# A change to a kernel

A Trainium2 kernel in Tile. Each change is traced through the code before it is run; then its result is given, and at the end why.

## The inputs

From the reference program:

~~~python
kernel_name = 'mk_macaron_d1_jaxref_r8_ae8249'
_drawn_inputs = setup_inputs
def setup_inputs(seed: int=0):
    np.random.seed(seed)
    _w = jnp.asarray
    def _L0_attn_setup():
        import jax, jax.numpy as jnp
        import numpy as np
        B, L, H, U = (4, 512, 128, 128)
        key = jax.random.key(seed)
        k0, k1, k2, k3 = jax.random.split(key, 4)
        inputs = jax.random.normal(k0, (B, L, H), dtype=jnp.float32)
        W_rkv = jax.random.normal(k1, (H, 3 * U), dtype=jnp.float32) / np.sqrt(H)
        b_rkv = jnp.zeros((3 * U,), dtype=jnp.float32)
        W_o = jax.random.normal(k2, (U, H), dtype=jnp.float32) / np.sqrt(U)
        b_o = jnp.zeros((H,), dtype=jnp.float32)
        r_min, r_max = (0.9, 0.999)
        u = jax.random.uniform(k3, (U,), dtype=jnp.float32)
        nu_log = jnp.log(-0.5 * jnp.log(u * (r_max ** 2 - r_min ** 2) + r_min ** 2))
        gamma_log = jnp.zeros((U,), dtype=jnp.float32)
        return {'inputs': inputs, 'W_rkv': W_rkv, 'b_rkv': b_rkv, 'W_o': W_o, 'b_o': b_o, 'nu_log': nu_log, 'gamma_log': gamma_log}
    _L0_attn_in = _L0_attn_setup()
    def _L0_ffn_setup():
        import jax, jax.numpy as jnp
        import numpy as np
        EPS = 1e-06
        N_EXPERTS = 8
        def _rms_norm(x, scale, eps=EPS):
            mean_sq = jnp.mean(x.astype(jnp.float32) ** 2, axis=-1, keepdims=True)
            s = scale.astype(jnp.float32) * jax.lax.rsqrt(mean_sq + eps)
            return x * s.astype(x.dtype)
        def _dist2(x, y):
            nx = jnp.sum(x ** 2, axis=-1)[..., :, None]
            ny = jnp.sum(y ** 2, axis=-1)[..., None, :]
            return nx + ny - 2.0 * (x @ y.T)
        key = jax.random.key(seed)
        ks = jax.random.split(key, 5)
        dim, hidden, E = (128, 256, N_EXPERTS)
        x = jax.random.normal(ks[0], (4, 256, dim), dtype=jnp.float32)
        scale = jnp.ones((dim,), dtype=jnp.float32)
        centroids = jax.random.normal(ks[1], (E, dim), dtype=jnp.float32)
        up_w = jax.random.normal(ks[2], (E, dim, hidden * 2), dtype=jnp.float32) * dim ** (-0.5)
        down_w = jax.random.normal(ks[3], (E, hidden, dim), dtype=jnp.float32) * hidden ** (-0.5)
        return {'x': x, 'scale': scale, 'centroids': centroids, 'up_w': up_w, 'down_w': down_w}
    _L0_ffn_in = _L0_ffn_setup()
    _d = {'L0_attn_inputs': _L0_attn_in['inputs'], 'L0_attn_W_rkv': _L0_attn_in['W_rkv'], 'L0_attn_b_rkv': _L0_attn_in['b_rkv'], 'L0_attn_W_o': _L0_attn_in['W_o'], 'L0_attn_b_o': _L0_attn_in['b_o'], 'L0_attn_nu_log': _L0_attn_in['nu_log'], 'L0_attn_gamma_log': _L0_attn_in['gamma_log'], 'L0_ffn_scale': _L0_ffn_in['scale'], 'L0_ffn_centroids': _L0_ffn_in['centroids'], 'L0_ffn_up_w': _L0_ffn_in['up_w'], 'L0_ffn_down_w': _L0_ffn_in['down_w']}
    _x0 = _d['L0_attn_inputs']
    _d['L0_attn_inputs'] = jax.random.normal(jax.random.fold_in(jax.random.key(seed), 1), (8, 512, 128), dtype=_x0.dtype)
    del _x0
    return _d
def setup_inputs(seed=0):
    import zlib
    import numpy as np
    out = dict(_drawn_inputs(seed))
    spreads = {'L0_attn_b_rkv': (0.0, 0.1),
     'L0_attn_b_o': (0.0, 0.1),
     'L0_attn_gamma_log': (0.0, 2.0),
     'L0_ffn_scale': (1.0, 0.2)}
    factors = {}
    for name, (base, spread) in spreads.items():
        noise = np.random.default_rng([zlib.crc32(name.encode()), seed]).standard_normal(out[name].shape)
        drawn = base * np.exp(spread * noise) if base else spread * noise
        out[name] = jnp.asarray(drawn.astype(out[name].dtype))
    for name, factor in factors.items():
        out[name] = (out[name] * factor).astype(out[name].dtype)
    return out
~~~

## The kernel

This version passes the check below.

~~~python
from contextlib import ExitStack
import concourse.bass as bass
import concourse.tile as tile
from concourse import mybir
from concourse._compat import with_exitstack
from concourse.bass import ts
from concourse.masks import make_identity
F32 = mybir.dt.float32
BF16 = mybir.dt.bfloat16
AF = mybir.ActivationFunctionType
ALU = mybir.AluOpType
AX = mybir.AxisListType
@with_exitstack
def kernel_body(
    ctx: ExitStack,
    tc: tile.TileContext,
    x_in: bass.AP,
    w_rkv: bass.AP,
    b_rkv: bass.AP,
    w_o: bass.AP,
    b_o: bass.AP,
    nu_log: bass.AP,
    gamma_log: bass.AP,
    ffn_scale: bass.AP,
    centroids: bass.AP,
    up_w: bass.AP,
    down_w: bass.AP,
    out: bass.AP,
):
    nc = tc.nc
    B, L, D = x_in.shape
    E, _, H2 = up_w.shape
    H = H2 // 2
    P = 128
    NT = L // P
    NHC = H // P
    assert D == P and L == 512 and w_rkv.shape[1] == 3 * P and w_o.shape[0] == P
    const = ctx.enter_context(tc.tile_pool(name="const", bufs=1))
    xpool = ctx.enter_context(tc.tile_pool(name="xpool", bufs=1))
    stat = ctx.enter_context(tc.tile_pool(name="stat", bufs=3))
    work = ctx.enter_context(tc.tile_pool(name="work", bufs=2))
    hid = ctx.enter_context(tc.tile_pool(name="hid", bufs=4))
    ps_up = ctx.enter_context(tc.tile_pool(name="ps_up", bufs=2, space=bass.MemoryType.PSUM))
    ps_acc = ctx.enter_context(tc.tile_pool(name="ps_acc", bufs=1, space=bass.MemoryType.PSUM))
    ps_mask = ctx.enter_context(tc.tile_pool(name="ps_mask", bufs=1, space=bass.MemoryType.PSUM))
    ps_side = ctx.enter_context(tc.tile_pool(name="ps_side", bufs=2, space=bass.MemoryType.PSUM))
    xb = [xpool.tile([P, NT, D], F32, tag=f"x{b}", name=f"x_{b}") for b in range(B)]
    def load_x(b: int):
        nc.sync.dma_start(out=xb[b], in_=x_in[b].rearrange("(t p) d -> p t d", p=P))
    load_x(0)
    NROW = E + 6
    rows = const.tile([NROW, P], F32, tag="rows", name="rows")
    nc.scalar.dma_start(out=rows[0:E, :], in_=centroids)
    for j, v in enumerate((ffn_scale, nu_log, gamma_log)):
        nc.scalar.dma_start(out=rows[E + j : E + j + 1, :], in_=v.unsqueeze(0))
    nc.scalar.dma_start(out=rows[E + 3 : E + 6, :], in_=b_rkv.rearrange("(j p) -> j p", p=P))
    up_sb = const.tile([P, E, H2], F32, tag="up_sb", name="up_sb")
    down_sb = const.tile([P, E, NHC, D], F32, tag="down_sb", name="down_sb")
    wrkv_sb = const.tile([P, 3 * P], F32, tag="wrkv_sb", name="wrkv_sb")
    wo_sb = const.tile([P, D], F32, tag="wo_sb", name="wo_sb")
    bo_sb = const.tile([P, D], F32, tag="bo_sb", name="bo_sb")
    for e in range(E):
        nc.sync.dma_start(out=up_sb[:, e, :], in_=up_w[e])
        nc.sync.dma_start(
            out=down_sb[:, e, :, :], in_=down_w[e].rearrange("(c p) d -> p c d", p=P)
        )
        if e == 1:
            load_x(1)
    nc.sync.dma_start(out=wrkv_sb, in_=w_rkv)
    nc.sync.dma_start(out=wo_sb, in_=w_o)
    nc.sync.dma_start(out=bo_sb, in_=b_o.partition_broadcast(P))
    for b in range(2, B):
        load_x(b)
    ident = const.tile([P, P], F32, tag="ident", name="ident")
    make_identity(nc, ident)
    ident_bf = const.tile([P, P], BF16, tag="ident_bf", name="ident_bf")
    nc.vector.tensor_copy(ident_bf, ident)
    ones = const.tile([P, P], F32, tag="ones", name="ones")
    nc.gpsimd.memset(ones, 1.0)
    sel = const.tile([E, E, P], BF16, tag="sel", name="sel")
    nc.vector.tensor_copy(sel, ident_bf[:E, :E].unsqueeze(2).to_broadcast([E, E, P]))
    desc = const.tile([P, NT, E], F32, tag="desc", name="desc")
    for e in range(E):
        nc.gpsimd.memset(desc[:, :, e : e + 1], float(E - e))
    mhalf = const.tile([P, NT], F32, tag="mhalf", name="mhalf")
    nc.gpsimd.memset(mhalf, -0.5)
    ps_rows = ps_side.tile([P, L], F32, tag="side", name="ps_rows")
    nc.tensor.transpose(ps_rows[:, :NROW], rows, ident[:NROW, :NROW])
    cols = const.tile([P, NROW], F32, tag="cols", name="cols")
    nc.vector.tensor_copy(cols, ps_rows[:, :NROW])
    scale_c = cols[:, E : E + 1]
    br_c, bk_c, bv_c = (cols[:, E + 3 + j : E + 4 + j] for j in range(3))
    c2 = const.tile([P, E], F32, tag="c2", name="c2")
    nc.vector.tensor_scalar_mul(c2, cols[:, :E], 2.0)
    csq = const.tile([P, E], F32, tag="csq", name="csq")
    nc.vector.tensor_mul(csq, cols[:, :E], cols[:, :E])
    ps_ny = ps_side.tile([P, L], F32, tag="side", name="ps_ny")
    nc.tensor.matmul(ps_ny[:, :E], ones, csq, start=True, stop=True)
    ny = const.tile([P, E], F32, tag="ny", name="ny")
    nc.vector.tensor_copy(ny, ps_ny[:, :E])
    neg_br = const.tile([P, 1], F32, tag="neg_br", name="neg_br")
    nc.vector.tensor_scalar_mul(neg_br, br_c, -1.0)
    nu = const.tile([P, 1], F32, tag="nu", name="nu")
    nc.scalar.activation(nu, cols[:, E + 1 : E + 2], AF.Exp)
    lam = const.tile([P, 1], F32, tag="lam", name="lam")
    nc.scalar.activation(lam, nu, AF.Exp, scale=-1.0)
    gam = const.tile([P, 1], F32, tag="gam", name="gam")
    nc.scalar.activation(gam, cols[:, E + 1 : E + 2], AF.Exp, bias=cols[:, E + 2 : E + 3])
    nc.vector.tensor_scalar_add(gam, gam, -1.0)
    lam_l = const.tile([P, L], F32, tag="lam_l", name="lam_l")
    nc.vector.tensor_copy(lam_l, lam.to_broadcast([P, L]))
    def norm_stats(x, n):
        bn = stat.tile([P, NT, nc.vector.BN_STATS_DIM], F32, tag="bn", name=f"bn_{n}")
        mv = stat.tile([P, NT, nc.vector.BN_AGGR_DIM], F32, tag="mv", name=f"mv_{n}")
        for t in range(NT):
            nc.vector.bn_stats(bn[:, t, :], x[:, t, :])
            nc.vector.bn_aggr(mv[:, t, :], bn[:, t, :])
        rstd = stat.tile([P, NT], F32, tag="rstd", name=f"rstd_{n}")
        nc.vector.tensor_scalar_add(rstd, mv[:, :, 1], 1e-5)
        nc.gpsimd.tensor_tensor(rstd, rstd, mhalf, ALU.pow)
        return mv, rstd
    def normalize(x, mv, rstd, n):
        xl = work.tile([P, NT, D], F32, tag="xl", name=f"xl_{n}")
        for t in range(NT):
            nc.vector.tensor_scalar(
                xl[:, t, :], x[:, t, :], mv[:, t, 0:1], rstd[:, t : t + 1],
                ALU.subtract, ALU.mult,
            )
        return xl
    def transposed(x, n):
        ps = ps_side.tile([P, L], F32, tag="side", name=f"ps_t_{n}")
        for t in range(NT):
            nc.tensor.transpose(ps[:, ts(t, P)], x[:, t, :], ident)
        return ps
    prepared = {}
    skip = {}
    acc = {}
    def prepare(i: int):
        b = i % B
        x = xb[b]
        mv, rstd = norm_stats(x, f"f{i}")
        yield
        rms = stat.tile([P, NT], F32, tag="rms", name=f"rms_{i}")
        nc.vector.tensor_mul(rms, rstd, rstd)
        nc.vector.tensor_mul(rms, rms, mv[:, :, 1])
        nc.vector.tensor_scalar_add(rms, rms, 1e-6)
        nc.gpsimd.tensor_tensor(rms, rms, mhalf, ALU.pow)
        xl = normalize(x, mv, rstd, f"f{i}")
        yield
        xs = work.tile([P, NT, D], F32, tag="xs", name=f"xs_{i}", bufs=3)
        nc.vector.scalar_tensor_tensor(xs, xl, 0.5, x, ALU.mult, ALU.add)
        skip[i] = xs
        for t in range(NT):
            nc.vector.tensor_scalar_mul(xl[:, t, :], xl[:, t, :], rms[:, t : t + 1])
        yield
        ps = transposed(xl, f"f{i}")
        xnT = work.tile([P, L], F32, tag="xnT", name=f"xnT_{i}")
        nc.scalar.activation(xnT, ps, AF.Copy, scale=scale_c)
        yield
        ps_d = ps_side.tile([P, L], F32, tag="side", name=f"ps_d_{i}")
        for t in range(NT):
            nc.tensor.matmul(ps_d[:, ts(t, E)], xnT[:, ts(t, P)], c2, start=True, stop=True)
        near = stat.tile([P, NT, E], F32, tag="near", name=f"near_{i}")
        nc.vector.tensor_tensor(
            near,
            ps_d[:, : NT * E].rearrange("p (t e) -> p t e", e=E),
            ny.unsqueeze(1).to_broadcast([P, NT, E]),
            ALU.subtract,
        )
        yield
        best = stat.tile([P, NT], F32, tag="best", name=f"best_{i}")
        nc.vector.tensor_reduce(best, near, AX.X, ALU.max)
        nc.vector.tensor_tensor(
            near, near, best.unsqueeze(2).to_broadcast([P, NT, E]), ALU.is_equal
        )
        nc.vector.tensor_mul(near, near, desc)
        first = stat.tile([P, NT], F32, tag="first", name=f"first_{i}")
        nc.vector.tensor_reduce(first, near, AX.X, ALU.max)
        onehot = stat.tile([P, NT, E], BF16, tag="onehot", name=f"onehot_{i}")
        nc.vector.tensor_tensor(
            onehot, desc, first.unsqueeze(2).to_broadcast([P, NT, E]), ALU.is_equal
        )
        yield
        ps_m = ps_side.tile([P, L], BF16, tag="side", name=f"ps_m_{i}")
        for t in range(NT):
            nc.tensor.transpose(ps_m[:E, ts(t, P)], onehot[:, t, :], ident_bf)
        maskT = work.tile([E, L], BF16, tag="maskT", name=f"maskT_{i}")
        nc.scalar.copy(maskT, ps_m[:E, :])
        prepared[i] = xnT, maskT
    def finish(i: int):
        b = i % B
        yT = work.tile([P, L], F32, tag="yT", name=f"yT_{i}")
        nc.scalar.copy(yT, acc.pop(i))
        yield
        ps = ps_side.tile([P, L], F32, tag="side", name=f"ps_y_{i}")
        for t in range(NT):
            nc.tensor.transpose(ps[:, ts(t, P)], yT[:, ts(t, P)], ident)
        nc.vector.scalar_tensor_tensor(
            xb[b], ps.rearrange("p (t d) -> p t d", d=D), 0.5, skip.pop(i), ALU.mult, ALU.add
        )
        if i >= B:
            nc.sync.dma_start(out=out[b].rearrange("(t p) d -> p t d", p=P), in_=xb[b])
    def attention(b: int):
        x = xb[b]
        mv, rstd = norm_stats(x, f"a{b}")
        yield
        xl = normalize(x, mv, rstd, f"a{b}")
        nc.gpsimd.tensor_tensor(
            x, x, bo_sb.unsqueeze(1).to_broadcast([P, NT, D]), ALU.add
        )
        yield
        xlT = work.tile([P, L], F32, tag="xlT", name=f"xlT_{b}")
        nc.scalar.copy(xlT, transposed(xl, f"a{b}"))
        yield
        def project(j: int):
            ps = ps_side.tile([P, L], F32, tag="side", name=f"ps_rkv_{b}_{j}")
            nc.tensor.matmul(ps, wrkv_sb[:, ts(j, P)], xlT, start=True, stop=True)
            return ps
        kT = work.tile([P, L], F32, tag="kT", name=f"kT_{b}")
        nc.scalar.activation(kT, project(1), AF.Exp, bias=bk_c)
        er = work.tile([P, L], F32, tag="er", name=f"er_{b}")
        nc.scalar.activation(er, project(0), AF.Exp, bias=neg_br, scale=-1.0)
        yield
        kv = work.tile([P, L], F32, tag="kv", name=f"kv_{b}")
        nc.vector.scalar_tensor_tensor(kv, project(2), bv_c, kT, ALU.add, ALU.mult)
        yield
        den = work.tile([P, L], F32, tag="den", name=f"den_{b}")
        nc.vector.tensor_tensor_scan(den, lam_l, kT, 0.0, ALU.mult, ALU.add)
        yield
        nc.vector.scalar_tensor_tensor(den, kT, gam, den, ALU.mult, ALU.add)
        nc.vector.tensor_scalar_add(den, den, 1e-6)
        yield
        nc.vector.scalar_tensor_tensor(den, er, 1.0, den, ALU.add, ALU.mult)
        yield
        for q in range(NT):
            nc.vector.reciprocal(den[:, ts(q, P)], den[:, ts(q, P)])
            yield
        num = work.tile([P, L], F32, tag="num", name=f"num_{b}")
        nc.vector.tensor_tensor_scan(num, lam_l, kv, 0.0, ALU.mult, ALU.add)
        yield
        nc.vector.scalar_tensor_tensor(num, kv, gam, num, ALU.mult, ALU.add)
        nc.vector.tensor_mul(num, num, den)
        yield
        ps = ps_side.tile([P, L], F32, tag="side", name=f"ps_o_{b}")
        for t in range(NT):
            nc.tensor.matmul(
                ps[:, ts(t, P)], num[:, ts(t, P)], wo_sb, start=True, stop=True
            )
        nc.vector.tensor_add(x, ps.rearrange("p (t d) -> p t d", d=D), x)
    def beside(i: int):
        if i > 0:
            yield from finish(i - 1)
            yield
        if i + 1 < 2 * B:
            yield from prepare(i + 1)
            yield
        if 0 < i <= B:
            yield from attention(i - 1)
    def expert_up(i: int, e: int, side):
        xnT, maskT = prepared[i]
        ps_b = ps_mask.tile([P, L], F32, tag="mask", name=f"ps_b_{i}_{e}")
        nc.tensor.matmul(ps_b, sel[:, e, :], maskT, start=True, stop=True)
        xe = work.tile([P, L], F32, tag="xe", name=f"xe_{i}_{e}")
        nc.vector.tensor_mul(xe, ps_b, xnT)
        hs = []
        for c in range(NHC):
            ps_g = ps_up.tile([P, L], F32, tag="g", name=f"ps_g_{i}_{e}_{c}")
            nc.tensor.matmul(
                ps_g, up_sb[:, e, H + c * P : H + (c + 1) * P], xe, start=True, stop=True
            )
            ps_a = ps_up.tile([P, L], F32, tag="a", name=f"ps_a_{i}_{e}_{c}")
            nc.tensor.matmul(ps_a, up_sb[:, e, ts(c, P)], xe, start=True, stop=True)
            h = hid.tile([P, L], F32, tag="h", name=f"h_{i}_{e}_{c}")
            nc.scalar.activation(h, ps_g, AF.Silu)
            nc.vector.tensor_mul(h, ps_a, h)
            hs.append(h)
            next(side, None)
        return hs
    def expert_down(i: int, e: int, hs):
        if e == 0:
            acc[i] = ps_acc.tile([P, L], F32, tag="acc", name=f"acc_{i}")
        for c in range(NHC):
            nc.tensor.matmul(
                acc[i], down_sb[:, e, c, :], hs[c],
                start=(e == 0 and c == 0), stop=(e == E - 1 and c == NHC - 1),
            )
    for _ in prepare(0):
        pass
    pending = None
    side = iter(())
    for i in range(2 * B):
        for e in range(E):
            hs = expert_up(i, e, side)
            if pending is not None:
                expert_down(*pending)
                if pending[0] < i:
                    side = beside(i)
            elif i == 0 and e == 0:
                side = beside(0)
            pending = (i, e, hs)
            next(side, None)
        for _ in side:
            pass
        side = iter(())
    expert_down(*pending)
    for _ in finish(2 * B - 1):
        pass
_INS = [
    'L0_attn_inputs', 'L0_attn_W_rkv', 'L0_attn_b_rkv', 'L0_attn_W_o', 'L0_attn_b_o',
    'L0_attn_nu_log', 'L0_attn_gamma_log', 'L0_ffn_scale', 'L0_ffn_centroids',
    'L0_ffn_up_w', 'L0_ffn_down_w',
]
_OUTS = [((8, 512, 128), 'float32')]
def kernel(**inputs):
    import numpy as _np
    import concourse.bacc as _bacc
    import concourse.tile as _tile
    from concourse import mybir as _mybir
    from concourse.bass_utils import run_bass_kernel_spmd as _run
    nc = _bacc.Bacc("TRN2", target_bir_lowering=False, num_devices=1)
    arrays, args = {}, []
    for name in _INS:
        a = _np.ascontiguousarray(inputs[name])
        arrays[f"in_{name}_dram"] = a
        args.append(nc.dram_tensor(f"in_{name}_dram", a.shape, _mybir.dt.from_np(a.dtype), kind="ExternalInput").ap())
    for i, (shape, dtype) in enumerate(_OUTS):
        dt = _mybir.dt.from_np(_np.dtype(dtype))
        args.append(nc.dram_tensor(f"out_{i}_dram", shape, dt, kind="ExternalOutput").ap())
    with _tile.TileContext(nc) as tc:
        kernel_body(tc, *args)
    r = _run(nc, [arrays], core_ids=[0])
    got = tuple(r.results[0][f"out_{i}_dram"] for i in range(len(_OUTS)))
    return got[0]
~~~

## The check

Each version is built for the chip and then run in the instruction-level simulator with its race detector on. The run must end, and the outputs must be finite and agree with the reference within bounds. A version can fail by a data race, a semaphore race, a deadlock, NaN or inf, wrong values, a read of memory that it has not written, or a refusal by the build. The simulator fills memory that was never written with NaN and refuses most reads of bytes that still belong to an earlier tile. Tile gives a tile its slot at its first write; tiles of one tag take their slots in the order in which the code first writes them, while other ready work may be reordered; a deadlock over slots is found when the kernel is built.

## Change 1, to the kernel above

~~~diff
--- before.py
+++ after.py
@@ -3,13 +3,16 @@
 import concourse.tile as tile
 from concourse import mybir
 from concourse._compat import with_exitstack
-from concourse.bass import ts
+from concourse.bass import ds, ts
 from concourse.masks import make_identity
 F32 = mybir.dt.float32
+F16 = mybir.dt.float16
 BF16 = mybir.dt.bfloat16
+I32 = mybir.dt.int32
 AF = mybir.ActivationFunctionType
 ALU = mybir.AluOpType
 AX = mybir.AxisListType
+PE = mybir.EngineType.PE
 @with_exitstack
 def kernel_body(
     ctx: ExitStack,
@@ -34,16 +37,21 @@
     P = 128
     NT = L // P
     NHC = H // P
-    assert D == P and L == 512 and w_rkv.shape[1] == 3 * P and w_o.shape[0] == P
+    GROUPS = ((0, 1, 2), (3, 4, 5, 6, 7))
+    TMAX = max(len(blocks) for blocks in GROUPS) * NT
+    JMAX = TMAX + E - 1
+    W = H2 + NHC * D
+    assert D == P and L == 512 and w_rkv.shape[1] == 3 * P and w_o.shape[0] == P and B == 8
+    assert TMAX * P // 2 <= 2048 and (TMAX + 1) * E <= 512
     const = ctx.enter_context(tc.tile_pool(name="const", bufs=1))
     xpool = ctx.enter_context(tc.tile_pool(name="xpool", bufs=1))
     stat = ctx.enter_context(tc.tile_pool(name="stat", bufs=3))
-    work = ctx.enter_context(tc.tile_pool(name="work", bufs=2))
-    hid = ctx.enter_context(tc.tile_pool(name="hid", bufs=4))
-    ps_up = ctx.enter_context(tc.tile_pool(name="ps_up", bufs=2, space=bass.MemoryType.PSUM))
-    ps_acc = ctx.enter_context(tc.tile_pool(name="ps_acc", bufs=1, space=bass.MemoryType.PSUM))
-    ps_mask = ctx.enter_context(tc.tile_pool(name="ps_mask", bufs=1, space=bass.MemoryType.PSUM))
-    ps_side = ctx.enter_context(tc.tile_pool(name="ps_side", bufs=2, space=bass.MemoryType.PSUM))
+    route_p = ctx.enter_context(tc.tile_pool(name="route", bufs=2))
+    work = ctx.enter_context(tc.tile_pool(name="work", bufs=3))
+    exp_p = ctx.enter_context(tc.tile_pool(name="exp", bufs=2))
+    dram = ctx.enter_context(tc.tile_pool(name="dram", bufs=1, space=bass.MemoryType.DRAM))
+    ps_t = ctx.enter_context(tc.tile_pool(name="ps_t", bufs=1, space=bass.MemoryType.PSUM))
+    ps_side = ctx.enter_context(tc.tile_pool(name="ps_side", bufs=3, space=bass.MemoryType.PSUM))
     xb = [xpool.tile([P, NT, D], F32, tag=f"x{b}", name=f"x_{b}") for b in range(B)]
     def load_x(b: int):
         nc.sync.dma_start(out=xb[b], in_=x_in[b].rearrange("(t p) d -> p t d", p=P))
@@ -54,50 +62,77 @@
     for j, v in enumerate((ffn_scale, nu_log, gamma_log)):
         nc.scalar.dma_start(out=rows[E + j : E + j + 1, :], in_=v.unsqueeze(0))
     nc.scalar.dma_start(out=rows[E + 3 : E + 6, :], in_=b_rkv.rearrange("(j p) -> j p", p=P))
-    up_sb = const.tile([P, E, H2], F32, tag="up_sb", name="up_sb")
-    down_sb = const.tile([P, E, NHC, D], F32, tag="down_sb", name="down_sb")
+    for b in range(1, B):
+        load_x(b)
+    wsb = const.tile([P, E * W], F32, tag="wsb", name="wsb")
     wrkv_sb = const.tile([P, 3 * P], F32, tag="wrkv_sb", name="wrkv_sb")
     wo_sb = const.tile([P, D], F32, tag="wo_sb", name="wo_sb")
     bo_sb = const.tile([P, D], F32, tag="bo_sb", name="bo_sb")
     for e in range(E):
-        nc.sync.dma_start(out=up_sb[:, e, :], in_=up_w[e])
+        nc.sync.dma_start(out=wsb[:, e * W : e * W + H2], in_=up_w[e])
         nc.sync.dma_start(
-            out=down_sb[:, e, :, :], in_=down_w[e].rearrange("(c p) d -> p c d", p=P)
-        )
-        if e == 1:
-            load_x(1)
+            out=wsb[:, e * W + H2 : (e + 1) * W].rearrange("p (c d) -> p c d", d=D),
+            in_=down_w[e].rearrange("(c p) d -> p c d", p=P),
+        )
     nc.sync.dma_start(out=wrkv_sb, in_=w_rkv)
     nc.sync.dma_start(out=wo_sb, in_=w_o)
     nc.sync.dma_start(out=bo_sb, in_=b_o.partition_broadcast(P))
-    for b in range(2, B):
-        load_x(b)
     ident = const.tile([P, P], F32, tag="ident", name="ident")
     make_identity(nc, ident)
-    ident_bf = const.tile([P, P], BF16, tag="ident_bf", name="ident_bf")
-    nc.vector.tensor_copy(ident_bf, ident)
     ones = const.tile([P, P], F32, tag="ones", name="ones")
     nc.gpsimd.memset(ones, 1.0)
-    sel = const.tile([E, E, P], BF16, tag="sel", name="sel")
-    nc.vector.tensor_copy(sel, ident_bf[:E, :E].unsqueeze(2).to_broadcast([E, E, P]))
-    desc = const.tile([P, NT, E], F32, tag="desc", name="desc")
+    ones_bf = const.tile([P, P], BF16, tag="ones_bf", name="ones_bf")
+    nc.gpsimd.memset(ones_bf, 1.0)
+    tri_f = const.tile([P, P], F32, tag="tri_f", name="tri_f")
+    nc.gpsimd.memset(tri_f, -1.0)
+    nc.gpsimd.affine_select(
+        out=tri_f, in_=tri_f, pattern=[[-1, P]], compare_op=ALU.is_ge, fill=0.0,
+        base=0, channel_multiplier=1,
+    )
+    tri = const.tile([P, P], BF16, tag="tri", name="tri")
+    nc.vector.tensor_copy(tri, tri_f)
+    desc = const.tile([P, TMAX, E], F32, tag="desc", name="desc")
     for e in range(E):
         nc.gpsimd.memset(desc[:, :, e : e + 1], float(E - e))
-    mhalf = const.tile([P, NT], F32, tag="mhalf", name="mhalf")
+    mhalf = const.tile([P, 2 * NT], F32, tag="mhalf", name="mhalf")
     nc.gpsimd.memset(mhalf, -0.5)
+    carries = []
+    for g, blocks in enumerate(GROUPS):
+        carry = const.tile([P, E, len(blocks) * NT], BF16, tag=f"carry{g}", name=f"carry{g}")
+        nc.gpsimd.memset(carry, 1.0)
+        nc.gpsimd.memset(carry[:, :, 0:1], 0.0)
+        carries.append(carry)
+    def iota(name, shape, pattern, base=0, mult=0, dtype=F32):
+        raw = const.tile(shape, I32, tag=f"{name}_i", name=f"{name}_i")
+        nc.gpsimd.iota(raw, pattern=pattern, base=base, channel_multiplier=mult)
+        t = const.tile(shape, dtype, tag=name, name=name)
+        nc.vector.tensor_copy(t, raw)
+        return t
+    col = iota("col", [P, P], [[1, P]], dtype=F16)
+    jrow = iota("jrow", [P, JMAX], [[1, JMAX]])
+    jrow128 = iota("jrow128", [1, JMAX], [[P, JMAX]])
+    tids = [
+        iota(f"tid{g}", [P, len(blocks) * NT], [[P, len(blocks) * NT]],
+             base=-len(blocks) * L // 2, mult=1, dtype=F16)
+        for g, blocks in enumerate(GROUPS)
+    ]
     ps_rows = ps_side.tile([P, L], F32, tag="side", name="ps_rows")
     nc.tensor.transpose(ps_rows[:, :NROW], rows, ident[:NROW, :NROW])
     cols = const.tile([P, NROW], F32, tag="cols", name="cols")
     nc.vector.tensor_copy(cols, ps_rows[:, :NROW])
     scale_c = cols[:, E : E + 1]
     br_c, bk_c, bv_c = (cols[:, E + 3 + j : E + 4 + j] for j in range(3))
-    c2 = const.tile([P, E], F32, tag="c2", name="c2")
-    nc.vector.tensor_scalar_mul(c2, cols[:, :E], 2.0)
-    csq = const.tile([P, E], F32, tag="csq", name="csq")
-    nc.vector.tensor_mul(csq, cols[:, :E], cols[:, :E])
+    c2 = const.tile([P, 2, E], F32, tag="c2", name="c2")
+    nc.vector.tensor_scalar(c2[:, 0, :], cols[:, :E], scale_c, 2.0, ALU.mult, ALU.mult)
+    nc.vector.tensor_mul(c2[:, 1, :], cols[:, :E], cols[:, :E])
     ps_ny = ps_side.tile([P, L], F32, tag="side", name="ps_ny")
-    nc.tensor.matmul(ps_ny[:, :E], ones, csq, start=True, stop=True)
-    ny = const.tile([P, E], F32, tag="ny", name="ny")
-    nc.vector.tensor_copy(ny, ps_ny[:, :E])
+    nc.tensor.matmul(
+        ps_ny[:, : 2 * E], ones, c2.rearrange("p a e -> p (a e)"), start=True, stop=True
+    )
+    ny = const.tile([P, 2, E], F32, tag="ny", name="ny")
+    nc.vector.tensor_copy(ny.rearrange("p a e -> p (a e)"), ps_ny[:, : 2 * E])
+    cw = const.tile([P, E], F32, tag="cw", name="cw")
+    nc.vector.scalar_tensor_tensor(cw, ny[:, 0, :], -1.0 / D, c2[:, 0, :], ALU.mult, ALU.add)
     neg_br = const.tile([P, 1], F32, tag="neg_br", name="neg_br")
     nc.vector.tensor_scalar_mul(neg_br, br_c, -1.0)
     nu = const.tile([P, 1], F32, tag="nu", name="nu")
@@ -109,108 +144,308 @@
     nc.vector.tensor_scalar_add(gam, gam, -1.0)
     lam_l = const.tile([P, L], F32, tag="lam_l", name="lam_l")
     nc.vector.tensor_copy(lam_l, lam.to_broadcast([P, L]))
-    def norm_stats(x, n):
+    def moments(b: int, n: str):
+        mv = stat.tile([P, NT, nc.vector.BN_AGGR_DIM], F32, tag="mv", name=f"mv_{n}")
         bn = stat.tile([P, NT, nc.vector.BN_STATS_DIM], F32, tag="bn", name=f"bn_{n}")
-        mv = stat.tile([P, NT, nc.vector.BN_AGGR_DIM], F32, tag="mv", name=f"mv_{n}")
-        for t in range(NT):
-            nc.vector.bn_stats(bn[:, t, :], x[:, t, :])
+        for t in range(NT):
+            nc.vector.bn_stats(bn[:, t, :], xb[b][:, t, :])
+        for t in range(NT):
             nc.vector.bn_aggr(mv[:, t, :], bn[:, t, :])
-        rstd = stat.tile([P, NT], F32, tag="rstd", name=f"rstd_{n}")
+        return mv
+    def transposed(ps, x):
+        for t in range(NT):
+            nc.tensor.transpose(ps[:, ts(t, P)], x[:, t, :], ident)
+    skip = {}
+    norms = {}
+    tables = {}
+    routed = {}
+    results = {}
+    def prepare(f: int, g: int, i: int):
+        b = GROUPS[g][i]
+        n = f"{f}_{b}"
+        T = len(GROUPS[g]) * NT
+        if i == 0:
+            near = route_p.tile([P, TMAX, E], F32, tag="near", name=f"near_{f}_{g}")
+            xn_d = dram.tile([T * P, D], F32, tag=f"xn_d{f}_{g}", name=f"xn_d_{f}_{g}")
+            tables[f, g] = near, xn_d
+        near, xn_d = tables[f, g]
+        mv = moments(b, f"f{n}")
+        rs = stat.tile([P, 2, NT], F32, tag="rs", name=f"rs_{n}", bufs=4)
+        nc.vector.tensor_scalar_add(rs[:, 0, :], mv[:, :, 1], 1e-5)
+        nc.vector.tensor_scalar(
+            rs[:, 1, :], mv[:, :, 1], 1.0 + 1e-6, 1e-11, ALU.mult, ALU.add
+        )
+        nc.gpsimd.tensor_tensor(
+            rs.rearrange("p a t -> p (a t)"), rs.rearrange("p a t -> p (a t)"), mhalf, ALU.pow
+        )
+        ps = ps_side.tile([P, L], F32, tag="side", name=f"ps_x_{n}")
+        transposed(ps, xb[b])
+        yield
+        xT = work.tile([P, L], F32, tag="xT", name=f"xT_{n}")
+        nc.scalar.copy(xT, ps)
+        yield
+        rstd, s = rs[:, 0, :], rs[:, 1, :]
+        nms = stat.tile([P, NT], F32, tag="nms", name=f"nms_{n}")
+        nc.vector.scalar_tensor_tensor(nms, mv[:, :, 0], -1.0, s, ALU.mult, ALU.mult)
+        ra = stat.tile([P, 2, NT], F32, tag="ra", name=f"ra_{n}")
+        nc.vector.tensor_scalar(ra[:, 0, :], rstd, 0.5, 1.0, ALU.mult, ALU.add)
+        nc.vector.scalar_tensor_tensor(
+            ra[:, 1, :], mv[:, :, 0], -0.5, rstd, ALU.mult, ALU.mult
+        )
+        ps_d = ps_side.tile([P, L], F32, tag="side", name=f"ps_d_{n}")
+        for t in range(NT):
+            nc.tensor.matmul(ps_d[:, ts(t, E)], xT[:, ts(t, P)], cw, start=True, stop=True)
+        xn = work.tile([P, NT, D], F32, tag="xn", name=f"xn_{n}")
+        for t in range(NT):
+            nc.scalar.activation(
+                xn[:, t, :], xb[b][:, t, :], AF.Identity,
+                bias=nms[:, t : t + 1], scale=s[:, t : t + 1],
+            )
+        nc.sync.dma_start(
+            out=xn_d[i * L : (i + 1) * L, :].rearrange("(t p) d -> p t d", p=P), in_=xn
+        )
+        yield
+        nc.vector.tensor_tensor(
+            near[:, ts(i, NT), :], ps_d[:, : NT * E].rearrange("p (t e) -> p t e", e=E),
+            s.unsqueeze(2).to_broadcast([P, NT, E]), ALU.mult,
+        )
+        xs = xpool.tile([P, NT, D], F32, tag=f"xs{b}", name=f"xs_{n}")
+        skip[b] = xs
+        for t in range(NT):
+            nc.vector.tensor_scalar(
+                xs[:, t, :], xb[b][:, t, :], ra[:, 0, t : t + 1], ra[:, 1, t : t + 1],
+                ALU.mult, ALU.add,
+            )
+        yield
+    def route(f: int, g: int):
+        n = f"{f}_{g}"
+        NBG = len(GROUPS[g])
+        T = NBG * NT
+        J = T + E - 1
+        ET = E * T
+        near, xn_d = tables[f, g]
+        near = near[:, :T, :]
+        nc.vector.tensor_tensor(
+            near, near, ny[:, 1, :].unsqueeze(1).to_broadcast([P, T, E]), ALU.subtract
+        )
+        best = stat.tile([P, TMAX], F32, tag="best", name=f"best_{n}")
+        best = best[:, :T]
+        nc.vector.tensor_reduce(best, near, AX.X, ALU.max)
+        nc.vector.tensor_tensor(
+            near, near, best.unsqueeze(2).to_broadcast([P, T, E]), ALU.is_equal
+        )
+        nc.vector.tensor_mul(near, near, desc[:, :T, :])
+        nc.vector.tensor_reduce(best, near, AX.X, ALU.max)
+        onehot = route_p.tile([P, E, T], BF16, tag=f"onehot{T}", name=f"onehot_{n}", bufs=1)
+        nc.vector.tensor_tensor(
+            onehot.rearrange("p e t -> p t e"), desc[:, :T, :],
+            best.unsqueeze(2).to_broadcast([P, T, E]), ALU.is_equal,
+        )
+        yield
+        oh = onehot.rearrange("p e t -> p (e t)")
+        cum = route_p.tile([P, E, T], BF16, tag=f"cum{T}", name=f"cum_{n}", bufs=1)
+        nc.vector.tensor_tensor_scan(
+            cum.rearrange("p e t -> p (e t)"), carries[g].rearrange("p e t -> p (e t)"), oh, 0.0,
+            ALU.mult, ALU.add,
+        )
+        ps_r = ps_side.tile([P, L], F32, tag="side", name=f"ps_r_{n}")
+        nc.tensor.matmul(ps_r[:, ET : ET + E], ones_bf, cum[:, :, T - 1], start=True, stop=True)
+        nc.tensor.matmul(ps_r[:, :ET], tri, oh, start=True, stop=False)
+        nc.tensor.matmul(
+            ps_r[:, :ET], ones_bf, cum.rearrange("p e t -> p (e t)"), start=False, stop=True
+        )
+        yield
+        full = route_p.tile([P, E], I32, tag="full", name=f"full_{n}")
+        nc.vector.tensor_scalar_add(full, ps_r[:, ET : ET + E], float(P - 1))
+        nc.vector.tensor_single_scalar(full, full, -P, ALU.bitwise_and)
+        own = route_p.tile([P, E], F32, tag="own", name=f"own_{n}")
+        nc.vector.tensor_copy(own, full)
+        end = route_p.tile([P, E], F32, tag="end", name=f"end_{n}")
+        nc.vector.tensor_tensor_scan(end, ones[:, :E], own, 0.0, ALU.mult, ALU.add)
+        base = route_p.tile([P, E], F32, tag="base", name=f"base_{n}")
+        nc.vector.tensor_sub(base, end, own)
+        slot = route_p.tile([P, E, TMAX], F32, tag="slot", name=f"slot_{n}")
+        slot = slot[:, :, :T]
+        nc.vector.tensor_tensor(
+            slot, ps_r[:, :ET].rearrange("p (e t) -> p e t", t=T),
+            base.unsqueeze(2).to_broadcast([P, E, T]), ALU.add,
+        )
+        nc.vector.tensor_mul(slot, slot, onehot)
+        pos = route_p.tile([P, TMAX], F32, tag="pos", name=f"pos_{n}")
+        pos = pos[:, :T]
+        nc.vector.tensor_reduce(pos, slot.rearrange("p e t -> p t e"), AX.X, ALU.add)
+        posi = route_p.tile([P, 3, TMAX], I32, tag="posi", name=f"posi_{n}", bufs=3)
+        nc.vector.tensor_copy(posi[:, 0, :T], pos)
+        nc.vector.tensor_single_scalar(
+            posi[:, 1, :T], posi[:, 0, :T], P - 1, ALU.bitwise_and
+        )
+        nc.vector.tensor_single_scalar(
+            posi[:, 2, :T], posi[:, 0, :T], 7, ALU.logical_shift_right
+        )
+        lohi = route_p.tile([P, 2, TMAX], F32, tag="lohi", name=f"lohi_{n}")
+        nc.vector.tensor_copy(lohi[:, :, :T], posi[:, 1:3, :T])
+        yield
+        trow = route_p.tile([P, TMAX, JMAX], F16, tag="trow", name=f"trow_{n}")
+        trow = trow[:, :T, :J]
+        nc.vector.tensor_tensor(
+            trow, lohi[:, 1, :T].unsqueeze(2).to_broadcast([P, T, J]),
+            jrow[:, :J].unsqueeze(1).to_broadcast([P, T, J]), ALU.is_equal,
+        )
+        nc.vector.tensor_tensor(
+            trow, trow, tids[g].unsqueeze(2).to_broadcast([P, T, J]), ALU.mult
+        )
+        ps_i = ps_side.tile([P, L], F32, tag="side", name=f"ps_i_{n}")
+        for t in range(T):
+            srow = route_p.tile([P, P], F16, tag="srow", name=f"srow_{n}_{t}", bufs=4)
+            nc.vector.tensor_scalar(srow, col, lohi[:, 0, t : t + 1], None, ALU.is_equal)
+            nc.tensor.matmul(
+                ps_i[:, :J], srow, trow[:, t, :], start=(t == 0), stop=(t == T - 1)
+            )
+            if t == T // 2 - 1:
+                yield
+        inv = route_p.tile([P, JMAX], I32, tag="inv", name=f"inv_{n}", bufs=2)
+        nc.vector.tensor_scalar_add(inv[:, :J], ps_i[:, :J], float(T * P // 2))
+        late = route_p.tile([1, JMAX, E], F32, tag="late", name=f"late_{n}")
+        late = late[:, :J, :]
+        nc.vector.tensor_tensor(
+            late, jrow128[:, :J].unsqueeze(2).to_broadcast([1, J, E]),
+            end[0:1, :].unsqueeze(1).to_broadcast([1, J, E]), ALU.is_ge,
+        )
+        ex = route_p.tile([1, JMAX], F32, tag="ex", name=f"ex_{n}")
+        nc.vector.tensor_reduce(ex[:, :J], late, AX.X, ALU.add)
+        place = route_p.tile([1, JMAX + 1], I32, tag="place", name=f"place_{n}", bufs=2)
+        nc.vector.tensor_scalar(
+            place[:, :J], ex[:, :J], float(E - 1), float(W), ALU.min, ALU.mult
+        )
+        routed[f, g] = xn_d, inv, place, posi
+        yield
+    pairs = [
+        (f, g, tiles)
+        for f in range(2) for g, blocks in enumerate(GROUPS)
+        for J in [len(blocks) * NT + E - 1]
+        for tiles in [list(range(j, min(j + 2, J))) for j in range(0, J, 2)]
+    ]
+    wdown = [wsb[:, H2 + c * D :] for c in range(NHC)]
+    xgs, xgTs, sgs, hTs, places = {}, {}, {}, {}, {}
+    gathered = [0]
+    def gather(limit: int):
+        while gathered[0] < min(limit, len(pairs)) and pairs[gathered[0]][:2] in routed:
+            f, g, tiles = pairs[gathered[0]]
+            xn_d, inv, _, _ = routed[f, g]
+            xg = xgs[gathered[0]] = exp_p.tile(
+                [P, 2, D], F32, tag="xg", name=f"xg_{gathered[0]}", bufs=6
+            )
+            for i, j in enumerate(tiles):
+                nc.gpsimd.indirect_dma_start(
+                    out=xg[:, i, :], out_offset=None, in_=xn_d[:, :],
+                    in_offset=bass.IndirectOffsetOnAxis(ap=inv[:, j : j + 1], axis=0),
+                )
+            gathered[0] += 1
+    def features_first(k: int):
+        xg = xgs.pop(k)
+        n = len(pairs[k][2])
+        ps_x = ps_t.tile([P, 2 * P], F32, tag="x", name=f"ps_xg_{k}")
+        for i in range(n):
+            nc.tensor.transpose(ps_x[:, ts(i, P)], xg[:, i, :], ident)
+        xgT = xgTs[k] = exp_p.tile([P, 2 * P], F32, tag="xgT", name=f"xgT_{k}")
+        nc.scalar.activation(xgT[:, : n * P], ps_x[:, : n * P], AF.Copy, scale=scale_c)
+    def load_places(k: int):
+        f, g, tiles = pairs[k]
+        if tiles[0] == 0:
+            J = len(GROUPS[g]) * NT + E - 1
+            _, vals = nc.values_load_multi_w_load_instructions(
+                routed[f, g][2][0:1, :J], engines=(PE,), min_val=0, max_val=(E - 1) * W,
+                skip_runtime_bounds_check_because="clamped to the last expert above",
+            )
+            places[f, g] = vals
+    def up(k: int):
+        load_places(k)
+        f, g, tiles = pairs[k]
+        n = len(tiles)
+        xgT = xgTs.pop(k)
+        hp = ps_t.tile([P, 2, H2], F32, tag="h", name=f"ps_h_{k}")
+        for i, j in enumerate(tiles):
+            nc.tensor.matmul(
+                hp[:, i, :], xgT[:, ts(i, P)], wsb[:, ds(places[f, g][j], H2)],
+                start=True, stop=True,
+            )
+        sg = sgs[k] = exp_p.tile([P, 2, H], F32, tag="sg", name=f"sg_{k}")
+        nc.scalar.activation(sg[:, :n, :], hp[:, :n, H:], AF.Silu)
+        nc.vector.tensor_mul(sg[:, :n, :], hp[:, :n, :H], sg[:, :n, :])
+    def hidden_first(k: int):
+        sg = sgs.pop(k)
+        n = len(pairs[k][2])
+        ps_hT = ps_t.tile([P, L], F32, tag="hT", name=f"ps_hT_{k}")
+        for i in range(n):
+            for c in range(NHC):
+                nc.tensor.transpose(ps_hT[:, ts(i * NHC + c, P)], sg[:, i, ts(c, P)], ident)
+        hT = hTs[k] = exp_p.tile([P, 2 * NHC * P], F32, tag="hT", name=f"hT_{k}")
+        nc.scalar.copy(hT[:, : n * NHC * P], ps_hT[:, : n * NHC * P])
+    def down(k: int):
+        f, g, tiles = pairs[k]
+        n = len(tiles)
+        if tiles[0] == 0:
+            rows_y = (len(GROUPS[g]) * NT + E - 1) * P
+            results[f, g] = dram.tile([rows_y, D], F32, tag=f"y_d{f}_{g}", name=f"y_d_{f}_{g}")
+        hT = hTs.pop(k)
+        ps_y = ps_t.tile([P, 2 * D], F32, tag="y", name=f"ps_y_{k}")
+        for i, j in enumerate(tiles):
+            for c in range(NHC):
+                nc.tensor.matmul(
+                    ps_y[:, ts(i, D)], hT[:, ts(i * NHC + c, P)],
+                    wdown[c][:, ds(places[f, g][j], D)], start=(c == 0), stop=(c == NHC - 1),
+                )
+        y = exp_p.tile([P, 2, D], F32, tag="y", name=f"y_{k}", bufs=3)
+        nc.scalar.copy(y[:, :n, :], ps_y[:, : n * D].rearrange("p (k d) -> p k d", d=D))
+        r0 = tiles[0] * P
+        nc.sync.dma_start(
+            out=results[f, g][r0 : r0 + n * P, :].rearrange("(k p) d -> p k d", p=P),
+            in_=y[:, :n, :],
+        )
+    def finish(f: int, b: int):
+        g = [b in blocks for blocks in GROUPS].index(True)
+        posi = routed[f, g][3]
+        yg = work.tile([P, NT, D], F32, tag="yg", name=f"yg_{f}_{b}")
+        for t in range(NT):
+            q = GROUPS[g].index(b) * NT + t
+            nc.gpsimd.indirect_dma_start(
+                out=yg[:, t, :], out_offset=None, in_=results[f, g][:, :],
+                in_offset=bass.IndirectOffsetOnAxis(ap=posi[:, 0, q : q + 1], axis=0),
+            )
+            if t % 2:
+                yield
+        yield
+        yield
+        nc.vector.scalar_tensor_tensor(xb[b], yg, 0.5, skip.pop(b), ALU.mult, ALU.add)
+        if f == 1:
+            nc.sync.dma_start(out=out[b].rearrange("(t p) d -> p t d", p=P), in_=xb[b])
+            yield
+    def attention(b: int):
+        yield from finish(0, b)
+        x = xb[b]
+        mv = moments(b, f"a{b}")
+        rstd = stat.tile([P, NT], F32, tag="rstd", name=f"rstd_{b}")
         nc.vector.tensor_scalar_add(rstd, mv[:, :, 1], 1e-5)
-        nc.gpsimd.tensor_tensor(rstd, rstd, mhalf, ALU.pow)
-        return mv, rstd
-    def normalize(x, mv, rstd, n):
-        xl = work.tile([P, NT, D], F32, tag="xl", name=f"xl_{n}")
-        for t in range(NT):
-            nc.vector.tensor_scalar(
-                xl[:, t, :], x[:, t, :], mv[:, t, 0:1], rstd[:, t : t + 1],
-                ALU.subtract, ALU.mult,
-            )
-        return xl
-    def transposed(x, n):
-        ps = ps_side.tile([P, L], F32, tag="side", name=f"ps_t_{n}")
-        for t in range(NT):
-            nc.tensor.transpose(ps[:, ts(t, P)], x[:, t, :], ident)
-        return ps
-    prepared = {}
-    skip = {}
-    acc = {}
-    def prepare(i: int):
-        b = i % B
-        x = xb[b]
-        mv, rstd = norm_stats(x, f"f{i}")
-        yield
-        rms = stat.tile([P, NT], F32, tag="rms", name=f"rms_{i}")
-        nc.vector.tensor_mul(rms, rstd, rstd)
-        nc.vector.tensor_mul(rms, rms, mv[:, :, 1])
-        nc.vector.tensor_scalar_add(rms, rms, 1e-6)
-        nc.gpsimd.tensor_tensor(rms, rms, mhalf, ALU.pow)
-        xl = normalize(x, mv, rstd, f"f{i}")
-        yield
-        xs = work.tile([P, NT, D], F32, tag="xs", name=f"xs_{i}", bufs=3)
-        nc.vector.scalar_tensor_tensor(xs, xl, 0.5, x, ALU.mult, ALU.add)
-        skip[i] = xs
-        for t in range(NT):
-            nc.vector.tensor_scalar_mul(xl[:, t, :], xl[:, t, :], rms[:, t : t + 1])
-        yield
-        ps = transposed(xl, f"f{i}")
-        xnT = work.tile([P, L], F32, tag="xnT", name=f"xnT_{i}")
-        nc.scalar.activation(xnT, ps, AF.Copy, scale=scale_c)
-        yield
-        ps_d = ps_side.tile([P, L], F32, tag="side", name=f"ps_d_{i}")
-        for t in range(NT):
-            nc.tensor.matmul(ps_d[:, ts(t, E)], xnT[:, ts(t, P)], c2, start=True, stop=True)
-        near = stat.tile([P, NT, E], F32, tag="near", name=f"near_{i}")
-        nc.vector.tensor_tensor(
-            near,
-            ps_d[:, : NT * E].rearrange("p (t e) -> p t e", e=E),
-            ny.unsqueeze(1).to_broadcast([P, NT, E]),
-            ALU.subtract,
-        )
-        yield
-        best = stat.tile([P, NT], F32, tag="best", name=f"best_{i}")
-        nc.vector.tensor_reduce(best, near, AX.X, ALU.max)
-        nc.vector.tensor_tensor(
-            near, near, best.unsqueeze(2).to_broadcast([P, NT, E]), ALU.is_equal
-        )
-        nc.vector.tensor_mul(near, near, desc)
-        first = stat.tile([P, NT], F32, tag="first", name=f"first_{i}")
-        nc.vector.tensor_reduce(first, near, AX.X, ALU.max)
-        onehot = stat.tile([P, NT, E], BF16, tag="onehot", name=f"onehot_{i}")
-        nc.vector.tensor_tensor(
-            onehot, desc, first.unsqueeze(2).to_broadcast([P, NT, E]), ALU.is_equal
-        )
-        yield
-        ps_m = ps_side.tile([P, L], BF16, tag="side", name=f"ps_m_{i}")
-        for t in range(NT):
-            nc.tensor.transpose(ps_m[:E, ts(t, P)], onehot[:, t, :], ident_bf)
-        maskT = work.tile([E, L], BF16, tag="maskT", name=f"maskT_{i}")
-        nc.scalar.copy(maskT, ps_m[:E, :])
-        prepared[i] = xnT, maskT
-    def finish(i: int):
-        b = i % B
-        yT = work.tile([P, L], F32, tag="yT", name=f"yT_{i}")
-        nc.scalar.copy(yT, acc.pop(i))
-        yield
-        ps = ps_side.tile([P, L], F32, tag="side", name=f"ps_y_{i}")
-        for t in range(NT):
-            nc.tensor.transpose(ps[:, ts(t, P)], yT[:, ts(t, P)], ident)
-        nc.vector.scalar_tensor_tensor(
-            xb[b], ps.rearrange("p (t d) -> p t d", d=D), 0.5, skip.pop(i), ALU.mult, ALU.add
-        )
-        if i >= B:
-            nc.sync.dma_start(out=out[b].rearrange("(t p) d -> p t d", p=P), in_=xb[b])
-    def attention(b: int):
-        x = xb[b]
-        mv, rstd = norm_stats(x, f"a{b}")
-        yield
-        xl = normalize(x, mv, rstd, f"a{b}")
+        nc.gpsimd.tensor_tensor(rstd, rstd, mhalf[:, :NT], ALU.pow)
+        yield
+        yield
+        nmr = stat.tile([P, NT], F32, tag="nmr", name=f"nmr_{b}")
+        nc.vector.scalar_tensor_tensor(nmr, mv[:, :, 0], -1.0, rstd, ALU.mult, ALU.mult)
+        xl = work.tile([P, NT, D], F32, tag="xl", name=f"xl_{b}")
+        for t in range(NT):
+            nc.scalar.activation(
+                xl[:, t, :], x[:, t, :], AF.Identity,
+                bias=nmr[:, t : t + 1], scale=rstd[:, t : t + 1],
+            )
         nc.gpsimd.tensor_tensor(
             x, x, bo_sb.unsqueeze(1).to_broadcast([P, NT, D]), ALU.add
         )
         yield
+        yield
+        ps = ps_side.tile([P, L], F32, tag="side", name=f"ps_xl_{b}")
+        transposed(ps, xl)
         xlT = work.tile([P, L], F32, tag="xlT", name=f"xlT_{b}")
-        nc.scalar.copy(xlT, transposed(xl, f"a{b}"))
+        nc.scalar.copy(xlT, ps)
         yield
         def project(j: int):
             ps = ps_side.tile([P, L], F32, tag="side", name=f"ps_rkv_{b}_{j}")
@@ -220,10 +455,11 @@
         nc.scalar.activation(kT, project(1), AF.Exp, bias=bk_c)
         er = work.tile([P, L], F32, tag="er", name=f"er_{b}")
         nc.scalar.activation(er, project(0), AF.Exp, bias=neg_br, scale=-1.0)
+        ps_v = project(2)
+        yield
         yield
         kv = work.tile([P, L], F32, tag="kv", name=f"kv_{b}")
-        nc.vector.scalar_tensor_tensor(kv, project(2), bv_c, kT, ALU.add, ALU.mult)
-        yield
+        nc.vector.scalar_tensor_tensor(kv, ps_v, bv_c, kT, ALU.add, ALU.mult)
         den = work.tile([P, L], F32, tag="den", name=f"den_{b}")
         nc.vector.tensor_tensor_scan(den, lam_l, kT, 0.0, ALU.mult, ALU.add)
         yield
@@ -241,69 +477,81 @@
         nc.vector.scalar_tensor_tensor(num, kv, gam, num, ALU.mult, ALU.add)
         nc.vector.tensor_mul(num, num, den)
         yield
+        yield
         ps = ps_side.tile([P, L], F32, tag="side", name=f"ps_o_{b}")
         for t in range(NT):
             nc.tensor.matmul(
                 ps[:, ts(t, P)], num[:, ts(t, P)], wo_sb, start=True, stop=True
             )
+        yield
         nc.vector.tensor_add(x, ps.rearrange("p (t d) -> p t d", d=D), x)
-    def beside(i: int):
-        if i > 0:
-            yield from finish(i - 1)
-            yield
-        if i + 1 < 2 * B:
-            yield from prepare(i + 1)
-            yield
-        if 0 < i <= B:
-            yield from attention(i - 1)
-    def expert_up(i: int, e: int, side):
-        xnT, maskT = prepared[i]
-        ps_b = ps_mask.tile([P, L], F32, tag="mask", name=f"ps_b_{i}_{e}")
-        nc.tensor.matmul(ps_b, sel[:, e, :], maskT, start=True, stop=True)
-        xe = work.tile([P, L], F32, tag="xe", name=f"xe_{i}_{e}")
-        nc.vector.tensor_mul(xe, ps_b, xnT)
-        hs = []
-        for c in range(NHC):
-            ps_g = ps_up.tile([P, L], F32, tag="g", name=f"ps_g_{i}_{e}_{c}")
-            nc.tensor.matmul(
-                ps_g, up_sb[:, e, H + c * P : H + (c + 1) * P], xe, start=True, stop=True
-            )
-            ps_a = ps_up.tile([P, L], F32, tag="a", name=f"ps_a_{i}_{e}_{c}")
-            nc.tensor.matmul(ps_a, up_sb[:, e, ts(c, P)], xe, start=True, stop=True)
-            h = hid.tile([P, L], F32, tag="h", name=f"h_{i}_{e}_{c}")
-            nc.scalar.activation(h, ps_g, AF.Silu)
-            nc.vector.tensor_mul(h, ps_a, h)
-            hs.append(h)
+        yield
+    def staggered(streams, lag: int):
+        waiting, active, turn = list(streams), [], 0
+        while waiting or active:
+            if waiting and (turn >= lag or not active):
+                active.append(waiting.pop(0))
+                turn = 0
+            turn += 1
+            for s in list(active):
+                if next(s, s) is s:
+                    active.remove(s)
+                else:
+                    yield
+    def routing(f: int, g: int):
+        yield from staggered([prepare(f, g, i) for i in range(len(GROUPS[g]))], 2)
+        yield from route(f, g)
+    def attentions(g: int):
+        yield from staggered([attention(b) for b in GROUPS[g]], 11)
+    def chain(*streams):
+        for s in streams:
+            yield from s
+    beside = {
+        (0, 0): (lambda: routing(0, 1), 1.0),
+        (0, 1): (lambda: chain(attentions(0), routing(1, 0)), 1.7),
+        (1, 0): (lambda: chain(attentions(1), routing(1, 1)), 3.9),
+        (1, 1): (lambda: chain(*(finish(1, b) for b in GROUPS[0])), 0.5),
+    }
+    ctx.enter_context(tc.manual_schedule())
+    for _ in routing(0, 0):
+        pass
+    side, rate, due = iter(()), 0.0, 0.0
+    def advance():
+        nonlocal due
+        due += rate
+        while due >= 1.0:
+            due -= 1.0
             next(side, None)
-        return hs
-    def expert_down(i: int, e: int, hs):
-        if e == 0:
-            acc[i] = ps_acc.tile([P, L], F32, tag="acc", name=f"acc_{i}")
-        for c in range(NHC):
-            nc.tensor.matmul(
-                acc[i], down_sb[:, e, c, :], hs[c],
-                start=(e == 0 and c == 0), stop=(e == E - 1 and c == NHC - 1),
-            )
-    for _ in prepare(0):
+    N = len(pairs)
+    gather(4)
+    features_first(0)
+    for k in range(N + 1):
+        if k < N and pairs[k][2][0] == 0:
+            for _ in side:
+                pass
+        gather(k + 5)
+        if k > 0:
+            hidden_first(k - 1)
+            advance()
+        if k < N:
+            up(k)
+            advance()
+        if k + 1 < N:
+            if k + 1 not in xgs:
+                for _ in side:
+                    pass
+                gather(k + 5)
+            features_first(k + 1)
+            advance()
+        if k > 0:
+            down(k - 1)
+            advance()
+        if k < N and pairs[k][2][0] == 0:
+            start, rate = beside[pairs[k][:2]]
+            side, due = start(), 0.0
+    for _ in side:
         pass
-    pending = None
-    side = iter(())
-    for i in range(2 * B):
-        for e in range(E):
-            hs = expert_up(i, e, side)
-            if pending is not None:
-                expert_down(*pending)
-                if pending[0] < i:
-                    side = beside(i)
-            elif i == 0 and e == 0:
-                side = beside(0)
-            pending = (i, e, hs)
-            next(side, None)
-        for _ in side:
-            pass
-        side = iter(())
-    expert_down(*pending)
-    for _ in finish(2 * B - 1):
+    for _ in staggered([finish(1, b) for b in GROUPS[1]], 2):
         pass
 _INS = [
     'L0_attn_inputs', 'L0_attn_W_rkv', 'L0_attn_b_rkv', 'L0_attn_W_o', 'L0_attn_b_o',
~~~

### Trace

1. Hunks, in order.
- Imports and constants: `ds`, F16, I32, PE, `GROUPS`, TMAX=20, JMAX=27, W=768.
- Pools: new `route`, `exp`, `dram`; `work` bufs=3; `ps_t` bufs=1; `ps_side` bufs=3.
- Loads: expert weights merged in `wsb` [P, 6144].
- Constants: `tri`, `carries`, iotas, `tids`, `cw`, `ny` [P,2,E].
- `prepare` rewritten, with `xn_d` in DRAM; `route` builds `inv`, `place`, `posi`.
- Expert pipeline over `pairs`: gather, transpose, up, hidden, down, result to DRAM.
- `finish` gathers rows; `attention` calls it; generators are staggered under `tc.manual_schedule()`.

2. PSUM space. Tags of `ps_t`: x 1 KiB (1 bank), h [2,512] fp32 (2 banks), hT (1), y (1), total 5. `ps_side` takes 3. The sum is 8 banks, exactly what exists. Each up matmul writes `hp[:, i, :]`, 512 fp32, one whole bank. SBUF: `work` has ten 2 KiB tags times 3, 60 KiB; x and xs 32 KiB; `wsb` 24 KiB; the rest is some tens of KiB. Far from the limit.

3. Weight layout. Expert e occupies e*768: up at 0..511, down chunks at 512 and 640. `load_places` reads values that `route` clamps to 7*768=5376. `wsb[:, ds(.., 512)]` ends at 5888 of 6144. `wdown[1]` has 6144-640=5504 columns, and 5376+128=5504: in range exactly. Columns `[:H]` are the linear part and `[H:]` the gate, as in the old `expert_up`; `AF.Silu` is applied to `H:`. Consistent.

4. Norm algebra. Old factor: rstd*(var*rstd²+1e-6)^-0.5 = (var+1e-6*(var+1e-5))^-0.5. New: `1.0 + 1e-6`, `1e-11`. Equal. `nms` is -mean*s, so `xn` is right, and `scale_c` multiplies after the transpose, where features lie on partitions. For distances, `cw` = 2*scale*c - colsum/D; x·cw equals the centred product, then times s. `ny[:,1]` is the squared norm of the centroid. `xs` = x*(1+rstd/2) - mean*rstd/2, the same as x+0.5*xl. Rounding differs slightly; a near-tied argmax could flip, but for 4096 tokens per pass that needs gaps around 1e-5, so it is unlikely.

5. Does the rank come out exclusive? `affine_select` keeps -1 where p-c>=0, so `tri` gives minus the count of p>=m in tile t. `cum` sums tiles up to t per partition: the carry is 0 at each expert's first tile and 1 elsewhere, so the scan restarts. Ones^T cum minus that suffix is all earlier tokens. Values in BF16 are at most 20, exact. In `ps_r`, totals sit in columns ET..ET+7 (160..167 for g=1). The later `start=True` on `:ET` clears only written bits of the bank, as the Trainium skill's PSUM page says of first_mm, and the finished totals keep their data. The third matmul, start=False, accumulates on bits just set. Correct.

6. Slots. `full` = (n+127)&-128 in int32; `end` its running sum; `base` the start. The sum of ceilings is at most T+7=J, so positions lie below J*128: 19 tiles (2432 rows) or 27 tiles (3456). `late` counts ends <= 128j, the right expert; unused trailing tiles get 8, clamped to 7.

7. Inverse table. `srow[p,m]` marks position mod 128, `trow` holds the token id where position>>7 equals j. Ids for g=1 run -1280..1279, for g=0 -768..767; `-len(blocks) * L // 2` gives -1280 and -768. FP16 has 11 significant bits, so all are exact. Adding T*P//2 restores 0..2559 or 0..1535. Padding slots sum to 0 and become 1280 or 768, valid rows. Thus every gathered byte is written: all `prepare` generators end before `route`, and `gather` requires the pair in `routed`. The order between DRAM writers and the indirect read goes through tile tracking on `xn_d`.

8. Pipeline trips. Pairs: 10, 14, 10, 14; N=48. At k=0, four gathered, `features_first(0)`, then gather to 5, `up(0)`, `features_first(1)`. At k=9, pair 10 is absent if routing(0,1) is unfinished: the loop drains `side` and gathers again. At k=10, `down(9)` precedes `start()`, so `finish(0, b)` for group 0 sees all 19 result tiles. At k=24 `down(23)` precedes attentions(1), likewise. At k=48 only `hidden_first(47)` and `down(47)` run, then the final finishes. The last pair of each group has n=1; readers use `:n`. `hp` slot 1 is not read then.

9. Does program order under manual scheduling deadlock on slots? `ps_t` tiles are read in the same function that writes them. `sg`: hidden_first(k-1) precedes up(k), 2 slots suffice. `xg`: at most pairs k+1..k+4 are unread after gather, against 6 slots.
`ps_side`: prepare with lag 2 gives A3 (ps_d) then B1 (ps_x), both read in the next round, so 2 live. Attention: `ps_v` lives from segment 10 to 12, `ps_o` from 22 to 23; with lag 11 A22 meets B11, so 2 live. `route` holds one across a yield. Three slots hold, and the main stream uses none.

10. SBUF rotation. `yg` lives segments 1..5; with lag 2 in the last finishes A5 reads before C1 writes, so two or three are live against 3. `mv` is used to segment 3: two live of 3. `posi`: three slots, four routes; the fourth comes after attentions(0) and its finishes have read the first. `inv` and `place` have two: route(1,0) follows all gathers and the load of (0,0). `onehot`/`cum` per T: previous readers are earlier. `xs{b}` f=1 follows finish(0,b). No cycle appears.

11. Operand rules. GpSimd ops touch SBUF only. `tensor_mul(sg, hp, sg)` has one PSUM input. DVE writes into PSUM are absent. Indirect DMAs are issued from GpSimd. Matmul pairs have matching dtypes: bf16/bf16, f16/f16, fp32/fp32. Remaining questions: the scan with BF16 output under the builder's precision check, and 27 register values on PE, with one or two still live from the group before at k=10. The printed lines do not show either limit, nor how the load helper walks `[0:1, :J]`; the Trainium skill does not say.

12. Weighing. No wrong index, missing writer or slot cycle was found. The riskiest new access is the register-addressed read of `wsb` together with the gathers by `inv`; `ALU.min` with `float(E - 1)` and `float(T * P // 2)` keep both in range. Residual risk lies in a build refusal over registers or the BF16 scan. The forecast is a pass.

Verdict before the run: it passes the check (chance of passing: 80 in 100).

### Result

The version passed the check.

## Why change 1 passed

A near version deadlocked:

~~~text
DeadlockException: Deadlock detected!
Tile ps_x_0_6_613 (needed by I-614, InstMatmult from kernel.py::157) is waiting for a slot of tag 'side' of pool 'ps_side' (bufs=3); all of that tag's slots are held by ps_x_0_3_536, ps_x_0_4_561, ps_x_0_5_585.
Tile mv_f0_6_599 (needed by I-605, InstBNStatsAggregate from kernel.py::153) is waiting for a slot of tag 'mv' of pool 'stat' (bufs=3); all of that tag's slots are held by mv_f0_3_522, mv_f0_4_547, mv_f0_5_571.
If the tiles on a line above must be live at the same time, raise bufs= for their tag or give some of them another tag.
  line 573, in kernel: with _tile.TileContext(nc) as tc:
~~~

From that version to this one:

~~~diff
--- before.py
+++ after.py
@@ -48,5 +48,5 @@
     stat = ctx.enter_context(tc.tile_pool(name="stat", bufs=3))
     route_p = ctx.enter_context(tc.tile_pool(name="route", bufs=2))
-    work = ctx.enter_context(tc.tile_pool(name="work", bufs=2))
+    work = ctx.enter_context(tc.tile_pool(name="work", bufs=3))
     exp_p = ctx.enter_context(tc.tile_pool(name="exp", bufs=2))
     dram = ctx.enter_context(tc.tile_pool(name="dram", bufs=1, space=bass.MemoryType.DRAM))
@@ -487,17 +487,21 @@
         nc.vector.tensor_add(x, ps.rearrange("p (t d) -> p t d", d=D), x)
         yield
-    def turns(streams):
-        streams = list(streams)
-        while streams:
-            for s in list(streams):
+    def staggered(streams, lag: int):
+        waiting, active, turn = list(streams), [], 0
+        while waiting or active:
+            if waiting and (turn >= lag or not active):
+                active.append(waiting.pop(0))
+                turn = 0
+            turn += 1
+            for s in list(active):
                 if next(s, s) is s:
-                    streams.remove(s)
+                    active.remove(s)
                 else:
                     yield
     def routing(f: int, g: int):
-        yield from turns([prepare(f, g, i) for i in range(len(GROUPS[g]))])
+        yield from staggered([prepare(f, g, i) for i in range(len(GROUPS[g]))], 2)
         yield from route(f, g)
     def attentions(g: int):
-        yield from turns([attention(b) for b in GROUPS[g]])
+        yield from staggered([attention(b) for b in GROUPS[g]], 11)
     def chain(*streams):
         for s in streams:
@@ -548,5 +552,5 @@
     for _ in side:
         pass
-    for _ in turns([finish(1, b) for b in GROUPS[1]]):
+    for _ in staggered([finish(1, b) for b in GROUPS[1]], 2):
         pass
 _INS = [
~~~

The easiest place to break is slot lifetime in `prepare` under `tc.manual_schedule()`. Its first segment writes `mv` and `ps_x`. The copy `nc.scalar.copy(xT, ps)` that frees `ps_x` is in the second segment, and the last readers of `mv` (`nms`, `ra`) are in the third. The `side` and `mv` tags each have 3 slots.

The near version's `turns` advances every stream one segment per round. Group 0 has three blocks and just fits. Group 1 has five, so blocks 3, 4 and 5 take all three slots of both tags in the first round. Block 6 then needs a fourth before any copy has been issued. The message shows this: `ps_x_0_6_613` waits on `ps_x_0_3_536`, `ps_x_0_4_561`, `ps_x_0_5_585`, and `mv_f0_6_599` waits on blocks 3 to 5.

The passing version admits a stream only at `turn >= lag`, or when none is active. With lag 2, block A's third segment runs beside B's first, so there are two live `side` tiles. A's third segment is issued first and holds the last reads of its `mv`, so only one `mv` tile is live at a time in issue order. With lag 11, attention's `ps_v` (segments 10 to 12) overlaps the previous block's `ps_o` (22 to 23), again two.

The rule comes from the message and the code: tiles live together in issue order must not outnumber `bufs` where the access that would free a slot stands behind the waiting write, on its engine or through a dependency.

On a chip. No chip run of this version is shown, and a pass in the simulator leaves that open.

The trace in hindsight. No step's conclusion is false, but step 10 overcounts. Step 9 decided it: its A3/B1 and A22/B11 pairings recount correctly, and step 10's two live `mv` tiles of 3 are a safe upper bound, since A3 reads A's `mv` before B1 writes its own. Its "two or three" live `yg` tiles are likewise two, because A5 reads before C1 writes. `side` and `mv` are the two tags on which the near version deadlocked.

Step 11's "one or two still live" is loose: 19 tiles make ten pairs, the last holding one tile, so exactly one value is live at k=10.

Step 11 left open the PE register count, the walk of `[0:1, :J]` and the BF16 scan output; the pass settles these for this build and the simulator only. Step 4's view that argmax flips are unlikely, with gaps "around 1e-5", was an estimate; the run agrees for these inputs.

To carry over. When generators are interleaved under a manual schedule, count for each tag how many streams stand between a tile's first write and its last read in the same round, using the largest group, and compare that with `bufs`.
